# A change to a kernel

A Trainium2 kernel in raw Bass for eight cores. Each change is traced through the code before it is run; then its result is given, and at the end why.

## The inputs

From the reference program:

~~~python
kernel_name = 'mk_seq_preln_d1_jaxref_1024_a17713'
def setup_inputs(seed: int = 0):
    np.random.seed(seed)
    _w = jnp.asarray
    def _L0_attn_setup():
        import jax, jax.numpy as jnp
        import numpy as np
        import math
        N_HEADS = 16
        def _rope_tables(seq_len, head_dim):
            pos = jnp.arange(seq_len, dtype=jnp.float32)
            freqs = jnp.exp(jnp.arange(0, head_dim, 2, dtype=jnp.float32) * (-math.log(10000.0) / head_dim))
            angles = pos[:, None] * freqs[None, :]
            cos_emb = jnp.zeros((seq_len, head_dim), jnp.float32).at[:, 0::2].set(jnp.cos(angles))
            sin_emb = jnp.zeros((seq_len, head_dim), jnp.float32).at[:, 1::2].set(jnp.sin(angles))
            return (cos_emb, sin_emb)
        key = jax.random.key(seed)
        ks = jax.random.split(key, 5)
        B, S, D = (2, 2048, 1024)
        scale = 1.0 / math.sqrt(D)
        return {'x': jax.random.normal(ks[0], (B, S, D), jnp.float32), 'Wq': jax.random.normal(ks[1], (D, D), jnp.float32) * scale, 'Wk': jax.random.normal(ks[2], (D, D), jnp.float32) * scale, 'Wv': jax.random.normal(ks[3], (D, D), jnp.float32) * scale, 'Wo': jax.random.normal(ks[4], (D, D), jnp.float32) * scale}
    _L0_attn_in = _L0_attn_setup()
    def _L0_ffn_setup():
        import jax, jax.numpy as jnp
        import numpy as np
        EPS = 1e-05
        def rmsnorm(x):
            return x * jax.lax.rsqrt(jnp.mean(x * x, axis=-1, keepdims=True) + EPS)
        def act_quant(x):
            scale = 127.0 / jnp.clip(jnp.max(jnp.abs(x), axis=-1, keepdims=True), 1e-05)
            q = jnp.clip(jnp.round(x * scale), -128.0, 127.0) / scale
            return x + jax.lax.stop_gradient(q - x)
        def weight_quant(w):
            scale = 1.0 / jnp.clip(jnp.mean(jnp.abs(w)), 1e-05)
            q = jnp.clip(jnp.round(w * scale), -1.0, 1.0) / scale
            return w + jax.lax.stop_gradient(q - w)
        def bitlinear(x, w, b):
            xq = act_quant(rmsnorm(x))
            wq = weight_quant(w)
            return jnp.einsum('bsd,fd->bsf', xq, wq) + b
        key = jax.random.key(seed)
        k0, k1, k2 = jax.random.split(key, 3)
        B, S, D, F = (2, 8192, 1024, 4096)
        x = jax.random.normal(k0, (B, S, D), dtype=jnp.float32)
        w1 = jax.random.normal(k1, (F, D), dtype=jnp.float32) * (1.0 / np.sqrt(D))
        b1 = jnp.zeros((F,), dtype=jnp.float32)
        w2 = jax.random.normal(k2, (D, F), dtype=jnp.float32) * (1.0 / np.sqrt(F))
        b2 = jnp.zeros((D,), dtype=jnp.float32)
        return {'x': x, 'w1': w1, 'b1': b1, 'w2': w2, 'b2': b2}
    _L0_ffn_in = _L0_ffn_setup()
    _d = {
        "L0_attn_x": _L0_attn_in["x"],
        "L0_attn_Wq": _L0_attn_in["Wq"],
        "L0_attn_Wk": _L0_attn_in["Wk"],
        "L0_attn_Wv": _L0_attn_in["Wv"],
        "L0_attn_Wo": _L0_attn_in["Wo"],
        "L0_ffn_w1": _L0_ffn_in["w1"],
        "L0_ffn_b1": _L0_ffn_in["b1"],
        "L0_ffn_w2": _L0_ffn_in["w2"],
        "L0_ffn_b2": _L0_ffn_in["b2"],
    }
    _x0 = _d["L0_attn_x"]
    _d["L0_attn_x"] = jax.random.normal(jax.random.fold_in(jax.random.key(seed), 1), (4, 4096, 1024), dtype=_x0.dtype)
    del _x0
    return _d
~~~

## The kernel

This version passes the check below. Parts that the changes do not touch are left out, as marked.

~~~python
import math
from contextlib import ExitStack
import numpy as np
import concourse.bass as bass
import concourse.mybir as mybir
from concourse.bass_utils import run_bass_kernel_spmd
F32 = mybir.dt.float32
BF16 = mybir.dt.bfloat16
F16 = mybir.dt.float16
F8 = mybir.dt.float8e4
AF = mybir.ActivationFunctionType
ALU = mybir.AluOpType
AX = mybir.AxisListType.X
B, S, D, FF = 4, 4096, 1024, 4096
TQ = S // 2
NDC = D // 128
NP = 8
NTB = S // 512
NQB = TQ // 512
NKT = S // 128
NBLK = NQB * NP
NIT = NBLK * NKT
NTT = TQ // 128
EPS = 1e-5
RND = 1536.0
SCALE = 0.125
NE = 6
NKC = 9
# ... lines 29 to 40 stand in the diff
        self.slot_step = {}
# ... lines 42 to 47 stand in the diff
        self.rows_out(NTT - 1)
    def share(self, step):
        return RATE + {1: SHIFT, 2: -SHIFT}.get(step % (NKT // 2), 0.0)
    def new_slot(self, kind, t, i, n, cost):
        self.slot[(kind, t, i)] = len(self.slot)
        if self.step < NSTEP:
            for _ in range(n):
                if self.free > 0:
                    self.free -= 1
                    self.burst[self.step] += 1
                    continue
                while self.credit <= 0:
                    self.step += 1
                    self.credit += self.share(self.step)
                if self.step >= NSTEP:
                    return
                self.ops[self.step] += 1
                self.credit -= cost
            self.slot_step[(kind, t, i)] = self.step
# ... lines 67 to 72 stand in the diff
    def rows_out(self, t):
        for hf in range(2):
            self.new_slot("f2", t, hf, 32, 1.0)
    def rows_in(self, t, lo, hi):
        for fc in range(lo, hi):
            self.new_slot("f1", t, fc, 8, 1.0)
    def wo(self, t):
        for hf in range(2):
            self.new_slot("wo", t, hf, 8, 1.0)
    def one_block(self, fb):
        self.not_before((fb + 1) * STEPS + WO_STEP)
        t0 = 4 * fb
        self.wo(t0)
        self.ln[(fb, 0)] = self.step + 2
        if fb == NQB - 1:
            return self.last_block()
# ... lines 89 to 109 stand in the diff
                self.turn(t - 1)
            self.rows_in(t, 4, 8)
            if t + 1 < NTT:
                self.new_slot("t1", t + 1, 0, 8, TR_COST)
            self.rows_out(t - 1)
        self.turn(NTT - 1)
PLAN = Plan()
def build_nc():
    nc = bass.Bass("TRN2", target_bir_lowering=False)
    def din(name, shape):
        return nc.dram_tensor(name, shape, F32, kind="ExternalInput").ap()
# ... lines 121 to 124 left out
    woT = din("woT", [D, D])
    w1T = din("w1T", [D, FF])
    w2T = din("w2T", [FF, D])
    b1r = din("b1r", [1, FF])
    b2r = din("b2r", [1, D])
# ... lines 130 to 133 left out
    y_out = nc.dram_tensor("y", [TQ, D], F32, kind="ExternalOutput").ap()
    kscr = nc.dram_tensor("kscr", [16, 2, 32, S], BF16).ap()
    qscr = nc.dram_tensor("qscr", [16, 2, 32, TQ], BF16).ap()
    vscr = nc.dram_tensor("vscr", [NP, 128, NKT, 128], BF16).ap()
    woscr = nc.dram_tensor("woscr", [D, D], BF16).ap()
    st_all = ExitStack()
    with st_all:
        def mk(stack, name, shape, dtype=F32):
            return stack.enter_context(nc.sbuf_tensor(name, shape, dtype))
        SEMS = [
            "sBAR", "dEYF", "dEYB", "dEYE", "dWk", "dWq", "dWv0", "dWv1", "dCS0",
            "dCS1", "dCS2", "dWOS",
            "dXa0", "dXa1", "dXa2", "dXa3", "dXa4", "dXa5", "dXa6", "dXa7",
            "dA0", "dA1", "dA2", "dA3", "aW1", "vST", "aR", "vZ", "gZ", "pZT", "aZT", "pKQ", "vKR",
            "aKS", "pN", "vN", "pV", "aVE", "dKS0", "dKS1", "dKS2", "dKS3", "dKS4",
# ... lines 149 to 156 stand in the diff
        SM = {n: st_all.enter_context(nc.semaphore(n)) for n in SEMS}
        eye_f = mk(st_all, "eye_f", [128, 128])
        eye_b = mk(st_all, "eye_b", [128, 128], BF16)
        eye_h = mk(st_all, "eye_h", [128, 128], F16)
        ones_f = mk(st_all, "ones_f", [128, 128])
        ones_b = mk(st_all, "ones_b", [128, 32], BF16)
        negG = mk(st_all, "negG", [128, NP])
# ... lines 164 to 189 left out
        Vp = [mk(st_all, "Vp0", [128, NKT, 128], BF16)]
# ... lines 191 to 204 left out
        vst = [mk(st_A, f"vst{i}", [128, NP, 4, 128], BF16) for i in range(NVS)]
# ... lines 206 to 223 left out
        KQ = []
        for kind in ("k", "q"):
            for i in range(4):
                KQ.append((0, kind, i))
# ... lines 228 to 233 left out
        def v_unit(v):
            tb, r = divmod(v, 8)
# ... lines 236 to 238 left out
        def kv_pair(e, b, sem):
            qb, m = divmod(b, NP)
            e.dma_start(out=Kp[b % 2][:],
                        in_=kscr[2 * m:2 * m + 2].rearrange(
                            "h a f s -> (h a f) s")).then_inc(sem, 16)
            e.dma_start(out=Qp[b % 2][:],
                        in_=qscr[2 * m:2 * m + 2, :, :,
                                 qb * 512:(qb + 1) * 512].rearrange(
                            "h a f s -> (h a f) s")).then_inc(sem, 16)
        @block.sync
        def _(e):
            def load_rot(lo, hi, sem):
                e.dma_start(out=cos_s[:, lo:hi], in_=cosT[:, lo:hi]
                            ).then_inc(sem, 16)
                e.dma_start(out=sin_s[:, lo:hi], in_=sinT[:, lo:hi]
                            ).then_inc(sem, 16)
            def store_kq(n):
                tb, kind, i = KQ[n]
                scr = kscr if kind == "k" else qscr
# ... lines 258 to 264 left out
            def store_v(tb, m, sem):
                e.dma_start(out=vscr[m, :, 4 * tb:4 * tb + 4, :],
                            in_=vst[tb % NVS][:, m, :, :]).then_inc(sem, 16)
# ... lines 268 to 284 left out
            for tb in range(1, NTB):
# ... lines 286 to 288 left out
                for i in range(slots):
# ... lines 290 to 293 left out
                    for m in range(NP)[3 * i:3 * i + 3] if slots > 1 else range(NP):
# ... lines 295 to 300 left out
            e.dma_start(out=Vp[0][:, NKT - 4:NKT, :],
                        in_=vscr[0, :, NKT - 4:NKT, :]
                        ).then_inc(SM["dV7"], 16)
            e.wait_ge(SM["aVE"], 8 * NTB)
            for m in range(4, NP):
                store_v(NTB - 1, m, VSEM[1])
            e.wait_ge(VSEM[1], 16 * (NP * 2 + NP - 1))
        @block.gpsimd
        def _(e):
            def load_w(src, dst, sem):
                for hf in range(2):
                    e.dma_start(
                        out=dst[:, 4 * hf:4 * hf + 4, :],
                        in_=src[hf * 512:(hf + 1) * 512, :].rearrange(
                            "(c p) f -> p c f", p=128)).then_inc(sem, 16)
# ... lines 316 to 319 left out
            for hf in range(2):
                e.dma_start(
                    out=wv_b[:, :, hf * 512:(hf + 1) * 512],
                    in_=wvT[:, hf * 512:(hf + 1) * 512].rearrange(
                        "(c p) f -> p c f", p=128)
# ... lines 325 to 330 stand in the diff
                e.tensor_scalar(zb[t % 2][:], xs[t % 8][:],
                                mv[t % 4][:, 0:1], rs[t % 4][:, 0:1],
                                ALU.subtract, ALU.mult
# ... lines 334 to 337 left out
            for i in range(NVS):
                e.wait_ge(VSEM[i], 16 * NP * len(range(i, NTB - 1, NVS)))
            e.dma_start(out=Vp[0][:, 0:NKT - 4, :],
                        in_=vscr[0, :, 0:NKT - 4, :]).then_inc(SM["dP1"], 16)
        @block.vector
        def _(e):
# ... lines 344 to 348 left out
            e.memset(nrnd[:], -RND)
            e.drain().then_inc(SM["vG"], 1)
            def stats(t):
                if t >= NKT:
# ... lines 353 to 362 left out
            def rot(n):
                tb, kind, i = KQ[n]
# ... lines 365 to 367 left out
                elif n == 8:
                    e.wait_ge(SM["dCS1"], 32)
                elif tb == 4:
# ... lines 371 to 374 left out
                e.tensor_tensor(kcs[n % NKC][:, 0, :], bank(n % 2),
                                cos_s[:, sl], ALU.mult)
                e.tensor_tensor(kcs[n % NKC][:, 1, :], bank(n % 2),
                                sin_s[:, sl], ALU.mult
                                ).then_inc(SM["vKR"], 1)
            def normmax(n):
                tb, kind, i = KQ[n]
                dst = knm if kind == "k" else qnm
                e.wait_ge(SM["pN"], n + 1)
                e.reduce_max(dst[:, i, tb:tb + 1], bank(4 + n % 2), axis=AX
                             ).then_inc(SM["vN"], 1)
            def norm_rows0(t):
# ... lines 387 to 389 left out
                e.tensor_scalar(zb[t % 2][:], xs[t][:], mv[t][:, 0:1],
                                rs[t][:, 0:1], ALU.subtract, ALU.mult
# ... lines 392 to 404 left out
            for n in range(8, NKQ):
                tb, kind, i = KQ[n]
                normmax(n - 3)
                rot(n)
                if kind == "k":
# ... lines 410 to 413 left out
            e.reduce_max(kqm[:, 0:4], knm[:], axis=AX)
            e.reduce_max(kqm[:, 4:8], qnm[:], axis=AX)
            e.wait_ge(SM["aW1"], 32)
            e.reduce_sum(w1s1[:], w1sum[:], axis=AX)
            e.drain().then_inc(SM["vG"], 1)
            e.wait_ge(SM["pG"], 1)
            e.reduce_max(g44[:], PS[0:4, 0:256].rearrange(
                "p (a b) -> p a b", b=64), axis=AX)
# ... lines 422 to 437 left out
        def _(e):
# ... lines 439 to 465 left out
            def evac_v(v):
                tb, i, hf = v_unit(v)
                e.wait_ge(SM["pV"], v + 1)
                if v % 8 == 0 and tb >= NVS:
                    e.wait_ge(VSEM[tb % NVS], 16 * NP * (tb // NVS))
# ... lines 471 to 547 left out
        def _(e):
# ... lines 549 to 566 left out
            def proj_kq(n):
                tb, kind, i = KQ[n]
                w = wk_b if kind == "k" else wq_b
                if n in (0, 4):
                    e.wait_ge(SM["dWk" if kind == "k" else "dWq"], 32)
# ... lines 572 to 657 left out
        w2q = mk(st_all, "w2q", [128, 32, D], F8)
        Vp.append(mk(st_all, "Vp1", [128, NKT, 128], BF16))
        Et = [mk(st_all, f"Et{i}", [128, 1024], BF16) for i in range(NE)]
# ... lines 661 to 667 stand in the diff
        b1b = mk(st_all, "b1b", [128, FF])
        b2b = mk(st_all, "b2b", [128, D])
        Dn = mk(st_all, "Dn", [128, 512])
        Cn = mk(st_all, "Cn", [128, 512])
        Tn = mk(st_all, "Tn", [128, 512])
        wgt = mk(st_all, "wgt", [128, 1024], BF16)
        w2sum = mk(st_all, "w2sum", [128, 32])
# ... lines 675 to 679 left out
        s1c = mk(st_all, "s1c", [128, 4])
        k1c = mk(st_all, "k1c", [128, 4])
# ... lines 682 to 686 left out
        s2a = mk(st_all, "s2a", [128, 1])
        mx1 = mk(st_all, "mx1", [128, 1])
        rr = mk(st_all, "rr", [128, 1])
# ... lines 690 to 698 stand in the diff
        def cV(b):
            return bank(6 if b < NP and b % 2 else 4)
        def cD(b):
            return bank(7 if b < NP and b % 2 else 5)
        SLOT = PLAN.slot
        K0 = SLOT[("wo", NTT - 4, 0)]
        TAIL_BANKS = [6 + K0 % 2, 6 + (K0 + 1) % 2, 0, 1, 2, 3, 4, 5]
        TAIL = range(NTT - 4, NTT)
        DONE = {}
        n_act = 0
        for (kind, t, i), k in SLOT.items():
            if kind == "t2" and t in TAIL:
                n_act += 1
                DONE[k] = (SM["aX"], n_act)
# ... lines 713 to 734 stand in the diff
        @block.sync
        def _(e):
            def load_kvq(b):
                if b >= 2:
                    e.wait_ge(SM["pSC"], NKT * (b - 1))
                kv_pair(e, b, DK[b % 2])
                if b >= 2:
                    e.wait_ge(SM["pAV"], NKT * (b - 1))
                e.dma_start(out=Vp[b % 2][:], in_=vscr[b % NP]
# ... lines 744 to 750 stand in the diff
                e.dma_start(out=wo_v.rearrange("p (c f) -> p c f", f=1024)
# ... lines 752 to 812 stand in the diff
                    e.dma_start(out=y1[t % NY][:],
                                in_=x_tm[t * 128:(t + 1) * 128, :]
                                ).then_inc(YL[t % NY], 16)
            def store_y(t):
                e.wait_ge(SM["vOUT"], t + 1)
# ... lines 818 to 824 stand in the diff
                                ).then_inc(SM["gB2"], 1)
                if t >= 1:
                    store_y(t - 1)
# ... lines 828 to 830 left out
            for i in range(NY):
                e.wait_ge(YS[i], 16 * len(range(i, NTT, NY)))
        @block.tensor
        def _(e):
            def score(it):
                b, j = divmod(it, NKT)
# ... lines 837 to 839 left out
                elif j == 0:
# ... lines 841 to 850 left out
            def values(it):
                b, j = divmod(it, NKT)
                E = Et[it % NE]
                if it == 0:
                    e.wait_ge(SM["dP1"], 16)
                elif j == 0:
                    e.wait_ge(DV[b % 2], 16 * ((b + 1) // 2))
                if j == 0:
                    if b >= 2:
                        e.wait_ge(SM["vEV"], b - 1 if b <= NP else b)
                    if b == 4:
                        e.wait_ge(SM["vW2s"], 2)
                e.wait_ge(SM["aEX"], it + 1)
                if it == NKT - 4:
                    e.wait_ge(SM["dV7"], 16)
                for r in range(4):
                    e.matmul(cV(b)[32 * r:32 * r + 32, :],
                             Vp[b % 2][:, j, 32 * r:32 * r + 32],
                             E[:, 512 * (r // 2):512 * (r // 2) + 512],
                             start=(j == 0), stop=(j == NKT - 1),
                             tile_position=(0, 32 * r), skip_group_check=True)
            def sums(it):
                b, j = divmod(it, NKT)
                for r in range(4):
                    E = Et[(it + r % 2) % NE]
                    mm = e.matmul(cD(b)[32 * r:32 * r + 32, :], ones_b[:],
                                  E[:, 512 * (r // 2):512 * (r // 2) + 512],
                                  start=(j == 0), stop=(j == NKT - 2),
# ... lines 879 to 882 left out
            def wait_slot(k):
                if 2 <= k < K0 + 2:
                    e.wait_ge(*DONE[k - 2])
                if k >= K0 + 8:
                    e.wait_ge(*DONE[k - 8])
            def side():
                for fb in range(NQB):
                    e.wait_ge(SM["vCTX"], NP * (fb + 1))
                    e.wait_ge(SM["dWO"], 16 * (fb + 1))
                    for w in range(4):
                        t = 4 * fb + w
                        yield from heads(t)
                        if t == LATE:
# ... lines 896 to 906 stand in the diff
                        yield from turn2(t - 1)
                    yield from ffn1(t, 4, 8)
                    if t + 1 < NTT:
                        yield from turn1(t + 1)
                    for hf in range(2):
                        yield from ffn2(t - 1, hf)
                yield from turn2(NTT - 1)
                for hf in range(2):
                    yield from ffn2(NTT - 1, hf)
            def product(t, out, rows, w, start, stop):
                if t >= LATE:
# ... lines 918 to 926 left out
            def heads(t):
                w = t % 4
                for hf in range(2):
                    k = SLOT[("wo", t, hf)]
                    wait_slot(k)
                    for m in range(NP):
                        mm = product(
                            t, xbank(k), ctx[:, m, w * 128:(w + 1) * 128],
                            wo_v[:, m * 1024 + hf * 512:
                                 m * 1024 + hf * 512 + 512],
                            m == 0, m == NP - 1)
                        if m == NP - 1:
                            mm.then_inc(SM["pX"], 1)
                        yield
            def turn1(t):
                k = SLOT[("t1", t, 0)]
                e.wait_ge(SM["vQ1"], t + 1)
                wait_slot(k)
                for c in range(NDC):
                    mm = e.transpose(
                        xbank(k).bitcast(F16)[:, c * 128:(c + 1) * 128],
                        q1s[:, c * 128:(c + 1) * 128], eye_h[:])
                    if c == NDC - 1:
# ... lines 950 to 959 stand in the diff
                    for c in range(NDC):
                        mm = product(
                            t, xbank(k), q1f[:, c, :],
                            w1q[:, c, fc * 512:(fc + 1) * 512],
                            c == 0, c == NDC - 1)
                        if c == NDC - 1:
                            mm.then_inc(SM["pX"], 1)
                        yield
            def turn2(t):
                for q in range(4):
                    k = SLOT[("t2", t, q)]
                    e.wait_ge(SM["vQ2"], 4 * t + q + 1)
                    wait_slot(k)
# ... lines 973 to 989 stand in the diff
                    mm = product(
                        t, xbank(k), q2t(t)[:, fc, :],
                        w2q[:, fc, hf * 512:(hf + 1) * 512],
                        fc == 0, fc == 31)
                    if fc == 31:
                        mm.then_inc(SM["pX"], 1)
                    yield
            units = side()
            score(0)
            for p in range(NSTEP):
                s = p % (NKT // 2)
                if p < STEPS:
                    its = range(2 * p - 2, 2 * p) if p else range(0)
                elif s == 1:
# ... lines 1004 to 1006 left out
                if p > STEPS:
                    score(2 * p)
                if p != STEPS:
# ... lines 1010 to 1014 left out
                if p < STEPS:
                    score(2 * p + 2)
                if p == STEPS - 1:
                    score(2 * p + 3)
                for _ in range(PLAN.burst[p] + PLAN.ops[p]):
                    next(units)
                if p == 58:
                    e.wait_ge(SM["vW2s"], 1)
                    e.wait_ge(SM["vEV"], 3)
                    e.matmul(bank(4)[:, 0:1], ones_f[:], w2s1[:], start=True,
                             stop=True, skip_group_check=True
                             ).then_inc(SM["pW2s"], 1)
# ... lines 1027 to 1029 left out
            for _ in units:
                pass
        @block.scalar
        def _(e):
            def ln_chain(fb, part):
                w = slice(1, 4) if part else slice(0, 1)
                e.wait_ge(SM["vLN"], 2 * fb + part + 1)
# ... lines 1037 to 1041 left out
            def gelu(t):
                for hf in range(2):
                    e.wait_ge(*DONE[SLOT[("f1", t, 4 * hf + 3)]])
                    hh = hs(t, hf * 2048, 2048)
# ... lines 1046 to 1053 left out
            for it in range(NIT):
                p = it // 2
                m = (it // NKT) % NP
                if p >= STEPS and it % 2 == 0:
                    for (fb, part), step in PLAN.ln.items():
                        if p == step:
                            ln_chain(fb, part)
                    for t in range(NTT - 4):
                        if p == PLAN.gelu[t]:
                            gelu(t)
                        if p == PLAN.rms[t]:
# ... lines 1065 to 1068 left out
                e.activation(Et[it % NE][:], Sp[it % 2], AF.Exp,
# ... lines 1070 to 1073 left out
            for t in TAIL:
                gelu(t)
                for q in range(4):
                    e.drain()
                    e.activation(Et[q][:], hs(t, q * 1024, 1024),
# ... lines 1079 to 1081 left out
                for q in range(4):
                    k = SLOT[("t2", t, q)]
                    e.wait_ge(SM["pX"], k + 1)
                    if q == 0:
                        e.wait_ge(SM["pX"], SLOT[("f2", t - 2, 1)] + 1)
                    e.activation(q2t(t)[:, 8 * q:8 * q + 8, :],
                                 xbank(k).bitcast(F16).rearrange(
# ... lines 1089 to 1092 left out
        def _(e):
            def ctx_copy(b):
                e.wait_ge(SM["pAV"], NKT * (b + 1))
# ... lines 1096 to 1103 left out
                e.drain()
                e.tensor_tensor(Dn[:], Dn[:], Tn[:], ALU.add)
                e.drain()
            def ctx_recip(hf):
# ... lines 1108 to 1120 stand in the diff
                        e.drain()
                        e.reduce_sum(w2s1[:], w2sum[:], axis=AX
                                     ).then_inc(SM["vW2s"], 1)
                    return
                if g < 64:
                    c, q = divmod(g - 32, 4)
                    dst = w1q[:, c, q * 1024:(q + 1) * 1024]
                    th, nth = thr1, nthr1
                else:
# ... lines 1130 to 1139 stand in the diff
                e.wait_ge(SM["pW2s"], 1)
                e.tensor_scalar(a2m[:], bank(4)[:, 0:1], 1.0 / (D * FF), 1e-5,
                                ALU.mult, ALU.max)
                e.drain().then_inc(SM["vW2s"], 1)
                e.tensor_scalar(a2q[:], a2m[:], 1.0 / 127.0, None, ALU.mult)
                e.tensor_scalar(thr2[:], a2m[:], 0.5, None, ALU.mult)
                e.tensor_scalar(nthr2[:], a2m[:], -0.5, None, ALU.mult)
                e.drain()
            def ln_stats(t, w):
                yt = y1[t % NY]
# ... lines 1150 to 1152 left out
                e.reduce_max(mxn[:, w, 0:1], yt[:], axis=AX)
                e.tensor_reduce(mxn[:, w, 1:2], yt[:], AX, ALU.min)
                e.drain()
                e.bn_aggr(lnmv[:, w, :], bs2[:])
            def ln_scales(fb, part):
                w = slice(1, 4) if part else slice(0, 1)
                e.drain()
                e.tensor_tensor(tA[:, w], mxn[:, w, 0], lnmv[:, w, 0],
                                ALU.subtract)
                e.tensor_tensor(tB[:, w], lnmv[:, w, 0], mxn[:, w, 1],
                                ALU.subtract)
                e.drain()
                e.tensor_tensor(tA[:, w], tA[:, w], tB[:, w], ALU.max)
                e.wait_ge(SM["aLN"], 2 * fb + part + 1)
                e.drain()
                e.tensor_tensor(tA[:, w], tA[:, w], r2[:, w], ALU.mult)
# ... lines 1169 to 1172 left out
                e.tensor_scalar(c1o[:, w], tA[:, w], a1q[:, 0:1], None,
                                ALU.mult)
                e.drain()
                e.scalar_tensor_tensor(s1c[:, w], r2[:, w], 127.0, tB[:, w],
                                       ALU.mult, ALU.mult)
                e.drain()
                e.tensor_tensor(tA[:, w], lnmv[:, w, 0], s1c[:, w], ALU.mult)
                e.drain()
                e.tensor_scalar(k1c[:, w], tA[:, w], -1.0, RND, ALU.mult,
                                ALU.add)
                e.drain()
# ... lines 1184 to 1206 stand in the diff
                             apply_absolute_value=True)
            def h_sums(t):
                if t in TAIL:
                    e.wait_ge(SM["aSQ"], t - TAIL[0] + 1)
                e.drain()
                e.reduce_sum(s2a[:], ss4[:], axis=AX).then_inc(SM["vSS"], 1)
                e.reduce_max(mx1[:], hm[:], axis=AX)
            def h_scales(t):
                e.wait_ge(SM["aRR"], t + 1)
                e.drain()
                e.tensor_scalar(am2[:], mx1[:], rr[:, 0:1], 1e-5, ALU.mult,
                                ALU.max)
                e.drain()
                e.tensor_scalar(c2o[t % 2][:], am2[:], a2q[:, 0:1], None,
                                ALU.mult)
                e.reciprocal(am2[:], am2[:])
                e.drain()
                e.scalar_tensor_tensor(s2c[:], rr[:], 127.0, am2[:], ALU.mult,
                                       ALU.mult)
# ... lines 1226 to 1242 stand in the diff
                    yh = y1[t % NY][:, i * 512:(i + 1) * 512]
                    if i == 0:
                        e.wait_ge(YL[t % NY], 16 * (t // NY + 1))
                    e.wait_ge(SM["pX"], k + 1)
                    e.tensor_tensor(yh, xbank(k), yh, ALU.add
                                    ).then_inc(SM["vX"], 1)
                    if i == 1:
                        e.drain()
                        ln_stats(t, t % 4)
                        if t % 4 in (0, 3):
                            e.drain().then_inc(SM["vLN"], 1)
                elif kind == "t1":
# ... lines 1255 to 1260 stand in the diff
                    e.wait_ge(SM["pX"], k + 1)
                    e.scalar_tensor_tensor(
                        hs(t, i * 512, 512), xbank(k),
                        c1o[:, t % 4:t % 4 + 1],
                        b1b[:, i * 512:(i + 1) * 512], ALU.mult,
                        ALU.add).then_inc(SM["vX"], 1)
# ... lines 1267 to 1270 left out
            def norm_rows(fb, part):
                ln_scales(fb, part)
                if part == 0:
                    quant1(4 * fb)
# ... lines 1275 to 1278 left out
            def ffn2_out(t, hf):
                k = SLOT[("f2", t, hf)]
                yh = y1[t % NY][:, hf * 512:(hf + 1) * 512]
                if hf == 0:
                    e.wait_ge(SM["gB2"], t + 1)
                e.wait_ge(SM["pX"], k + 1)
                e.scalar_tensor_tensor(yh, xbank(k), c2o[t % 2][:, 0:1], yh,
                                       ALU.mult, ALU.add
                                       ).then_inc(SM["vX"], 1)
# ... lines 1288 to 1290 left out
            for p in range(NIT // 2):
                qb, ls = divmod(p, STEPS)
                s = p % (NKT // 2)
                if p >= NKT // 2:
                    b = p // (NKT // 2) - 1
                    if s == 1:
# ... lines 1297 to 1323 stand in the diff
                        quant_rows(t)
                    if p == PLAN.rms[t] + 2:
                        quant2(t, 2)
                        quant2(t, 3)
# ... lines 1328 to 1331 left out
            for u in SLOT:
                if u in PLAN.slot_step:
                    continue
                kind, t, i = u
                if kind == "f2" and i == 0 and t < NTT - 1:
                    h_stats(t + 1, 0)
                    h_stats(t + 1, 1)
                    h_sums(t + 1)
# ... lines 1340 to 1346 stand in the diff
        barrier_all()
    return nc
def _rope_tables():
    pos = np.arange(S, dtype=np.float32)
# ... lines 1351 to 1357 left out
def kernel(L0_attn_x, L0_attn_Wq, L0_attn_Wk, L0_attn_Wv, L0_attn_Wo,
# ... lines 1359 to 1380 left out
    def own_first(a, qh, axis):
        lo, hi = np.split(a, 2, axis=axis)
        pair = (hi, lo) if qh else (lo, hi)
        return np.ascontiguousarray(np.concatenate(pair, axis=axis))
# ... lines 1385 to 1388 left out
    for c in range(8):
        b, qh = c // 2, c % 2
        in_maps.append({
            "x_tm": own_first(x[b], qh, 0),
            "wqE": wqE_h, "wkE": wkE_h, "wvT": wvT_h, "woT": woT_h,
            "w1T": w1T_h, "w2T": w2T_h, "b1r": b1r_h, "b2r": b2r_h,
# ... lines 1395 to 1403 left out
~~~

## The check

Each version is built for the chip and then run in the instruction-level simulator with its race detector on. The run must end, and the outputs must be finite and agree with the reference within bounds. A version can fail by a data race, a semaphore race, a deadlock, NaN or inf, wrong values, a read of memory that it has not written, or a refusal by the build. The simulator fills memory that was never written with NaN and refuses most reads of bytes that still belong to an earlier tile.

## Change 1, to the kernel above

~~~diff
--- before.py
+++ after.py
@@ -29,12 +29,15 @@
 NVS = 3
 NY = 5
 STEPS = NP * NKT // 2
-RATE = 5.0
+RATE = 4.25
 SHIFT = 3.6
-TR_COST = 0.4
+TR_COST = 0.26
 WO_STEP = 5
-BURST = 26
+BURST = 28
 NSTEP = NQB * STEPS
+NCH = 96
+NEARLY = 80
+LATE_STEP = STEPS + 14
 class Plan:
     def __init__(self):
         self.slot = {}
@@ -42,6 +45,7 @@
         self.ops = [0] * NSTEP
         self.burst = [0] * NSTEP
         self.ln, self.gelu, self.rms = {}, {}, {}
+        self.stat = {}
         self.step, self.credit, self.free = STEPS, 0.0, 0
         for fb in range(NQB):
             self.one_block(fb)
@@ -67,6 +71,8 @@
     def not_before(self, step):
         if self.step < step:
             self.step, self.credit = step, self.share(step)
+    def after_copy(self, step):
+        return step + 1 if step % (NKT // 2) == 0 else step
     def turn(self, t):
         for k in range(4):
             self.new_slot("t2", t, k, 8, TR_COST)
@@ -89,21 +95,32 @@
         for t in range(t0 + 1, t0 + 4):
             self.wo(t)
         self.ln[(fb, 1)] = self.step + 1
+        self.new_slot("t1", t0, 0, 8, TR_COST)
+        if t0:
+            self.turn(t0 - 1)
         for t in range(t0, t0 + 4):
-            self.rows_in(t, 0, 8)
+            self.rows_in(t, 0, 2)
+            if t > t0:
+                self.turn(t - 1)
+            self.rows_in(t, 2, 8)
+            if t < t0 + 3:
+                self.new_slot("t1", t + 1, 0, 8, TR_COST)
             g = self.step + 1
-            self.gelu[t], self.rms[t] = g, g + 6
+            s0 = self.after_copy(g + 1)
+            s1 = self.after_copy(s0 + 1)
+            self.gelu[t], self.stat[t], self.rms[t] = g, (s0, s1), s1 + 3
             self.not_before(g)
             if t:
                 self.free = BURST
                 self.rows_out(t - 1)
-            self.not_before(g + 10)
-        assert self.rms[t0 + 3] + 3 < (fb + 2) * STEPS, self.rms
+            self.not_before(self.rms[t] + 3)
+        assert self.rms[t0 + 3] + 4 < (fb + 2) * STEPS, self.rms
     def last_block(self):
         t0 = NTT - 4
         self.new_slot("t1", t0, 0, 8, TR_COST)
         for t in range(t0 + 1, NTT):
             self.wo(t)
+        self.turn(t0 - 1)
         for t in range(t0, NTT):
             self.rows_in(t, 0, 4)
             if t > t0:
@@ -149,8 +166,8 @@
             "dKS5", "dKS6", "dKS7", "dKS8", "dKS9",
             "dVS0", "dVS1", "dVS2", "dVS7", "dV7", "dP0", "dP1", "dHB", "vG", "pG", "aG",
             "dK0", "dK1", "dV0", "dV1", "pSC", "aEX", "pAV", "vEV", "vCTX",
-            "dB", "dWs0", "dWs1", "dWs2", "dWs3", "vWq", "vW2s", "pW2s",
-            "dWO", "dT1", "dT2a", "dT2b", "dXr0", "dXr1", "dXr2", "dXr3", "dXr4", "dXr5",
+            "dB1", "dB2", "dWs0", "dWs1", "dWs2", "dWs3", "dWx0", "dWx1", "vWq", "vW2s", "pW2s",
+            "dWO", "dXr0", "dXr1", "dXr2", "dXr3", "dXr4", "dXr5",
             "pX", "vX", "aX", "aSQ", "vLN", "aLN", "vQ1", "gB2", "aGE", "vSS", "aRR",
             "vQ2", "vOUT", "dY0", "dY1", "dY2", "dY3", "dY4", "dY5",
         ]
@@ -325,6 +342,8 @@
                 ).then_inc(SM["dWv0" if hf == 0 else "dWv1"], 16)
             e.dma_start(out=eye_h[:], in_=eyef).then_inc(SM["dEYE"], 16)
             for t in range(4, NKT):
+                if t == 16:
+                    e.dma_start(out=woscr, in_=woT).then_inc(SM["dWOS"], 16)
                 e.wait_ge(SM["aR"], t + 1)
                 if t >= 2:
                     e.wait_ge(SM["pZT"], t - 1)
@@ -661,7 +680,7 @@
         h = mk(st_all, "h", [128, FF])
         q1s = mk(st_all, "q1s", [128, D], F16)
         q1f = mk(st_all, "q1f", [128, NDC, 128], BF16)
-        q2s = [mk(st_all, f"q2s{i}", [128, 1024], F16) for i in range(2)]
+        q2s = [mk(st_all, f"q2s{i}", [128, 1024], F16) for i in range(4)]
         q2f = mk(st_all, "q2f", [128, 32, 128], BF16)
         y1 = [mk(st_all, f"y1_{i}", [128, D]) for i in range(NY)]
         ctx = mk(st_all, "ctx", [128, NP, 512], BF16)
@@ -690,9 +709,16 @@
         am2 = mk(st_all, "am2", [128, 1])
         s2c = mk(st_all, "s2c", [128, 1])
         c2o = [mk(st_all, f"c2o{i}", [128, 1]) for i in range(2)]
+        wx = [b2b, y1[NY - 1]]
         wst = [h[:, i * 1024:(i + 1) * 1024] for i in range(4)]
         wo_v = h.ap().bitcast(BF16)
         WSEM = [SM[f"dWs{i}"] for i in range(4)]
+        XWSEM = [SM[f"dWx{i}"] for i in range(2)]
+        def chunk_home(g):
+            if g < NEARLY:
+                return wst[g % 4], WSEM[g % 4], 16 * (g // 4 + 1)
+            i = g - NEARLY
+            return wx[i % 2][:], XWSEM[i % 2], 16 * (i // 2 + 1)
         YL = [SM[f"dXr{i}"] for i in range(NY)]
         YS = [SM[f"dY{i}"] for i in range(NY)]
         Sp = [PS[:, 0:1024], PS[:, 1024:2048]]
@@ -713,22 +739,14 @@
             else:
                 DONE[k] = (SM["vX"], k + 1 - n_act)
         hk = [Kp[i].ap().bitcast(F32) for i in range(2)]
-        qe = [Et[i].ap().bitcast(F16) for i in (4, 5)]
         def spare(t):
             return t in TAIL and t % 2 == 1
         def hs(t, lo, n):
             if spare(t):
                 return hk[lo // 2048][:, lo % 2048:lo % 2048 + n]
             return h[:, lo:lo + n]
-        def q2row(t, q):
-            if t in TAIL and q >= 2:
-                return qe[q - 2]
-            return q2s[q % 2][:]
         def q2t(t):
             return Vp[0] if spare(t) else q2f
-        q1b = q1s.ap().bitcast(BF16)
-        q2b = [x.ap().bitcast(BF16) for x in q2s]
-        DT2 = [SM["dT2a"], SM["dT2b"]]
         LATE = TAIL[0]
         def xbank(k):
             return bank(6 + k % 2 if k < K0 else TAIL_BANKS[(k - K0) % 8])
@@ -744,7 +762,7 @@
                             ).then_inc(DV[b % 2], 16)
             def load_wo(fb):
                 if fb == 0:
-                    e.wait_ge(SM["vWq"], 96)
+                    e.wait_ge(SM["vWq"], NEARLY)
                     e.wait_ge(SM["dWOS"], 16)
                 else:
                     e.wait_ge(SM["vQ2"], 4 * 4 * fb)
@@ -752,61 +770,40 @@
                             [:, 0:NDC, :],
                             in_=woscr.rearrange("(c p) f -> p c f", p=128)
                             ).then_inc(SM["dWO"], 16)
-            def flip1(t):
-                e.wait_ge(SM["vQ1"], t + 1)
-                if t:
-                    e.wait_ge(SM["pX"], SLOT[("f1", t - 1, 7)] + 1)
-                e.dma_start_transpose(q1f[:], q1b).then_inc(SM["dT1"], 16)
-            def flip2(t, q):
-                e.wait_ge(SM["vQ2"], 4 * t + q + 1)
-                if t and q == 0:
-                    e.wait_ge(SM["pX"], SLOT[("f2", t - 1, 1)] + 1)
-                e.dma_start_transpose(q2f[:, 8 * q:8 * q + 8, :], q2b[q % 2]
-                                      ).then_inc(DT2[q % 2], 16)
             load_kvq(1)
             for p in range(NSTEP):
                 b, s = divmod(p, NKT // 2)
                 if s == 0 and 1 <= b < NBLK - 1:
                     load_kvq(b + 1)
-                    if b == 1:
+                    if b == 5:
                         e.dma_start(out=b1b[:], in_=b1r.partition_broadcast(128)
-                                    ).then_inc(SM["dB"], 16)
-                        e.dma_start(out=b2b[:], in_=b2r.partition_broadcast(128)
-                                    ).then_inc(SM["dB"], 16)
+                                    ).then_inc(SM["dB1"], 16)
                 if p == STEPS - 1:
                     load_wo(0)
-                if p == PLAN.ln[(p // STEPS - 1, 0)] if p >= STEPS else False:
-                    flip1(4 * (p // STEPS - 1))
-                for t in range(LATE):
-                    if p == PLAN.gelu[t] and t % 4 < 3:
-                        flip1(t + 1)
-                    if p == PLAN.rms[t]:
-                        flip2(t, 0)
-                        flip2(t, 1)
+                for t in range(3, LATE, 4):
                     if p == PLAN.rms[t] + 2:
-                        flip2(t, 2)
-                        flip2(t, 3)
-                    if p == PLAN.rms[t] + 3 and t % 4 == 3:
                         load_wo(t // 4 + 1)
         @block.gpsimd
         def _(e):
-            for g in range(96):
+            def load_chunk(g):
+                dst, sem, _ = chunk_home(g)
+                if g < 32 or g >= 64:
+                    c = g % 32
+                    e.dma_start(out=dst, in_=w2T[c * 128:(c + 1) * 128, :]
+                                ).then_inc(sem, 16)
+                else:
+                    c, q = divmod(g - 32, 4)
+                    e.dma_start(out=dst,
+                                in_=w1T[c * 128:(c + 1) * 128,
+                                        q * 1024:(q + 1) * 1024]
+                                ).then_inc(sem, 16)
+            for g in range(NEARLY):
                 if g >= 4:
                     e.wait_ge(SM["vWq"], g - 3)
-                if g == 64:
-                    e.dma_start(out=woscr, in_=woT).then_inc(SM["dWOS"], 16)
-                if g < 32 or g >= 64:
-                    c = g % 32
-                    e.dma_start(out=wst[g % 4],
-                                in_=w2T[c * 128:(c + 1) * 128, :]
-                                ).then_inc(WSEM[g % 4], 16)
-                else:
-                    c, q = divmod(g - 32, 4)
-                    e.dma_start(out=wst[g % 4],
-                                in_=w1T[c * 128:(c + 1) * 128,
-                                        q * 1024:(q + 1) * 1024]
-                                ).then_inc(WSEM[g % 4], 16)
+                load_chunk(g)
             def load_x(fb):
+                if fb == 1:
+                    e.wait_ge(SM["vWq"], NCH)
                 for t in range(4 * fb, 4 * fb + 4):
                     if t >= NY:
                         e.wait_ge(YS[t % NY], 16 * (t // NY))
@@ -818,7 +815,14 @@
                 e.dma_start(out=y_out[t * 128:(t + 1) * 128, :],
                             in_=y1[t % NY][:]).then_inc(YS[t % NY], 16)
             load_x(0)
-            e.wait_ge(SM["dB"], 32)
+            for g in range(NEARLY, NCH):
+                if g >= NEARLY + 2:
+                    e.wait_ge(SM["vWq"], g - 1)
+                load_chunk(g)
+            e.wait_ge(SM["vWq"], NCH)
+            e.dma_start(out=b2b[:], in_=b2r.partition_broadcast(128)
+                        ).then_inc(SM["dB2"], 16)
+            e.wait_ge(SM["dB2"], 16)
             for t in range(NTT):
                 e.wait_ge(SM["vQ1"], t + 1)
                 e.tensor_tensor(y1[t % NY][:], y1[t % NY][:], b2b[:], ALU.add
@@ -896,11 +900,20 @@
                             yield from turn1(t)
                     if fb == NQB - 1:
                         break
+                    yield from turn1(4 * fb)
+                    if fb:
+                        yield from turn2(4 * fb - 1)
                     for t in range(4 * fb, 4 * fb + 4):
-                        yield from ffn1(t, 0, 8)
+                        yield from ffn1(t, 0, 2)
+                        if t % 4:
+                            yield from turn2(t - 1)
+                        yield from ffn1(t, 2, 8)
+                        if t % 4 < 3:
+                            yield from turn1(t + 1)
                         if t:
                             for hf in range(2):
                                 yield from ffn2(t - 1, hf)
+                yield from turn2(LATE - 1)
                 for t in TAIL:
                     yield from ffn1(t, 0, 4)
                     if t > LATE:
@@ -950,10 +963,9 @@
                         mm.then_inc(SM["pX"], 1)
                     yield
             def ffn1(t, lo, hi):
-                if t >= LATE:
-                    e.wait_ge(*DONE[SLOT[("t1", t, 0)]])
-                else:
-                    e.wait_ge(SM["dT1"], 16 * (t + 1))
+                e.wait_ge(*DONE[SLOT[("t1", t, 0)]])
+                if t == 0:
+                    e.wait_ge(SM["vWq"], 64)
                 for fc in range(lo, hi):
                     k = SLOT[("f1", t, fc)]
                     wait_slot(k)
@@ -973,17 +985,15 @@
                     for c in range(8):
                         mm = e.transpose(
                             xbank(k).bitcast(F16)[:, c * 128:(c + 1) * 128],
-                            q2row(t, q)[:, c * 128:(c + 1) * 128], eye_h[:])
+                            q2s[q][:, c * 128:(c + 1) * 128], eye_h[:])
                         if c == 7:
                             mm.then_inc(SM["pX"], 1)
                         yield
             def ffn2(t, hf):
                 if hf == 0:
-                    if t >= LATE:
-                        e.wait_ge(*DONE[SLOT[("t2", t, 3)]])
-                    else:
-                        e.wait_ge(DT2[0], 32 * (t + 1))
-                        e.wait_ge(DT2[1], 32 * (t + 1))
+                    e.wait_ge(*DONE[SLOT[("t2", t, 3)]])
+                if t == 0 and hf == 0:
+                    e.wait_ge(SM["vWq"], NCH)
                 k = SLOT[("f2", t, hf)]
                 wait_slot(k)
                 for fc in range(32):
@@ -1108,13 +1118,17 @@
                 e.reciprocal(Dn[:, hf * 256:(hf + 1) * 256],
                              Dn[:, hf * 256:(hf + 1) * 256])
             def ctx_mult(b):
+                if b % NP == 0 and b:
+                    e.wait_ge(SM["pX"],
+                              SLOT[("wo", 4 * (b // NP) - 1, 1)] + 1)
                 e.drain()
                 e.tensor_tensor(ctx[:, b % NP, :], Cn[:], Dn[:], ALU.mult
                                 ).then_inc(SM["vCTX"], 1)
             def w_chunk(g):
-                e.wait_ge(WSEM[g % 4], 16 * (g // 4 + 1))
+                src, sem, landed = chunk_home(g)
+                e.wait_ge(sem, landed)
                 if g < 32:
-                    e.reduce_sum(w2sum[:, g:g + 1], wst[g % 4], axis=AX,
+                    e.reduce_sum(w2sum[:, g:g + 1], src, axis=AX,
                                  apply_absolute_value=True
                                  ).then_inc(SM["vWq"], 1)
                     if g == 31:
@@ -1130,10 +1144,9 @@
                     dst = w2q[:, g - 64, :]
                     th, nth = thr2, nthr2
                 e.drain()
-                e.tensor_scalar(wgt[:], wst[g % 4], nth[:, 0:1], None,
-                                ALU.is_lt)
-                e.drain()
-                e.scalar_tensor_tensor(dst, wst[g % 4], th[:, 0:1], wgt[:],
+                e.tensor_scalar(wgt[:], src, nth[:, 0:1], None, ALU.is_lt)
+                e.drain()
+                e.scalar_tensor_tensor(dst, src, th[:, 0:1], wgt[:],
                                        ALU.is_gt, ALU.subtract,
                                        saturate=False).then_inc(SM["vWq"], 1)
             def w2_scale():
@@ -1184,23 +1197,16 @@
             def quant1(t):
                 w = t % 4
                 e.drain()
-                if t:
-                    e.wait_ge(SM["dT1"], 16 * min(t, LATE))
-                q = e.tensor_scalar(q1s[:], y1[t % NY][:], s1c[:, w:w + 1],
-                                    k1c[:, w:w + 1], ALU.mult, ALU.add)
-                if t < LATE:
-                    e.drain()
-                    q = e.tensor_scalar(q1b, q1s[:], RND, None, ALU.subtract)
-                q.then_inc(SM["vQ1"], 1)
+                e.tensor_scalar(q1s[:], y1[t % NY][:], s1c[:, w:w + 1],
+                                k1c[:, w:w + 1], ALU.mult, ALU.add
+                                ).then_inc(SM["vQ1"], 1)
             def h_stats(t, hf):
                 e.wait_ge(SM["aGE"], 2 * t + hf + 1)
                 e.drain()
                 for q in range(2) if t not in TAIL else ():
                     hq = h[:, hf * 2048 + q * 1024:hf * 2048 + (q + 1) * 1024]
-                    if t and hf == 0:
-                        e.wait_ge(DT2[q], 32 * t)
-                    e.scalar_tensor_tensor(q2s[q][:], hq, 1.0, hq, ALU.mult,
-                                           ALU.mult,
+                    e.scalar_tensor_tensor(q2s[2 * hf + q][:], hq, 1.0, hq,
+                                           ALU.mult, ALU.mult,
                                            accum_out=ss4[:, 2 * hf + q:
                                                          2 * hf + q + 1])
                 e.reduce_max(hm[:, hf:hf + 1], hs(t, hf * 2048, 2048), axis=AX,
@@ -1226,17 +1232,11 @@
                 e.drain()
             def quant2(t, q):
                 e.drain()
-                if t > LATE and q == 0:
+                if t and q == 0:
                     e.wait_ge(SM["pX"], SLOT[("t2", t - 1, 3)] + 1)
-                if t <= LATE and q < (4 if t < LATE else 2) and t + q // 2:
-                    e.wait_ge(DT2[q % 2], 32 * t + 16 * (q // 2))
-                r = e.tensor_scalar(q2row(t, q), hs(t, q * 1024, 1024),
-                                    s2c[:, 0:1], RND, ALU.mult, ALU.add)
-                if t < LATE:
-                    e.drain()
-                    r = e.tensor_scalar(q2b[q % 2], q2row(t, q), RND, None,
-                                        ALU.subtract)
-                r.then_inc(SM["vQ2"], 1)
+                e.tensor_scalar(q2s[q][:], hs(t, q * 1024, 1024), s2c[:, 0:1],
+                                RND, ALU.mult, ALU.add
+                                ).then_inc(SM["vQ2"], 1)
             def evac(kind, t, i):
                 k = SLOT[(kind, t, i)]
                 if kind == "wo":
@@ -1255,6 +1255,13 @@
                     e.wait_ge(SM["pX"], k + 1)
                     e.tensor_scalar(
                         q1f[:], xbank(k).bitcast(F16).rearrange(
+                            "p (c q) -> p c q", q=128), RND, None,
+                        ALU.subtract).then_inc(SM["vX"], 1)
+                elif kind == "t2":
+                    e.wait_ge(SM["pX"], k + 1)
+                    e.tensor_scalar(
+                        q2f[:, 8 * i:8 * i + 8, :],
+                        xbank(k).bitcast(F16).rearrange(
                             "p (c q) -> p c q", q=128), RND, None,
                         ALU.subtract).then_inc(SM["vX"], 1)
                 elif kind == "f1":
@@ -1297,27 +1304,30 @@
                         ctx_copy(b)
                     if s in (2, 3):
                         ctx_recip(s - 2)
-                    if s == 4:
+                    if s == (7 if b % NP == 0 and b else 4):
                         ctx_mult(b)
                 if qb == 0:
-                    while g < 96 and 4 * g < 3 * (ls + 1):
+                    while g < NEARLY and 8 * g < 5 * (ls + 1):
                         w_chunk(g)
                         g += 1
                     if ls == 60:
                         w2_scale()
                     continue
                 if p == STEPS:
-                    e.wait_ge(SM["dB"], 32)
+                    e.wait_ge(SM["dB1"], 16)
                 for u, step in PLAN.slot_step.items():
                     if step == p:
                         evac(*u)
                 for (fb, part), step in PLAN.ln.items():
                     if p == step:
                         norm_rows(fb, part)
+                while g < NCH and 5 * (g - NEARLY) <= 2 * (p - LATE_STEP):
+                    w_chunk(g)
+                    g += 1
                 for t in range(NTT - 4):
-                    if p == PLAN.gelu[t] + 1:
+                    if p == PLAN.stat[t][0]:
                         h_stats(t, 0)
-                    if p == PLAN.gelu[t] + 2:
+                    if p == PLAN.stat[t][1]:
                         h_stats(t, 1)
                         h_sums(t)
                     if p == PLAN.rms[t]:
@@ -1340,7 +1350,7 @@
                     quant_rows(t + 1)
                     quant2(t + 1, 2)
                     quant2(t + 1, 3)
-                if kind != "t2":
+                if kind != "t2" or t < LATE:
                     evac(*u)
                 if kind == "wo" and i == 1 and t in (NTT - 4, NTT - 1):
                     norm_rows(NQB - 1, int(t == NTT - 1))
~~~

### Trace

1. The diff, in order:
 - Constants: RATE 4.25, TR_COST 0.26, BURST 28, NCH/NEARLY/LATE_STEP. The Plan gains `stat`, and every row gets t1/t2 slots.
 - Semaphores: dB, dT1, dT2a, dT2b leave; dB1, dB2, dWx0, dWx1 enter, so the count is unchanged.
 - The woscr cast copy moves to the earlier gpsimd loop at t == 16.
 - q2s grows from 2 to 4 tiles. `wx` borrows b2b and y1[4] for chunks 80..95. `qe`, `q1b`, `q2b` and all DMA transposes go.
 - SP loses the flips; load_wo moves to rms+2; b1b loads at b == 5.
 - gpsimd splits its chunk loop and loads b2b late.
 - PE calls turn1/turn2 for all rows.
 - Vector: ctx_mult waits on pX and moves to s = 7 for the first head; quant1, h_stats and quant2 lose DT waits; t2 evacuation is added; chunk pacing changes.

2. Does the slot order in the Plan match the PE generator? Plan: four wo, t1(t0), turn(t0-1), then per row f1 0..1, turn(t-1) if t > t0, f1 2..7, t1(t+1), f2(t-1). `side()` yields turn1(4fb), turn2(4fb-1), ffn1(0,2), turn2, ffn1(2,8), turn1, ffn2: identical, with 8, 8 and 32 yields per slot. In the last block, `self.turn(t0 - 1)` follows the wo slots, and `yield from turn2(LATE - 1)` follows the heads loop. They match.

3. Does the Plan's assert hold?
 - fb 0 starts at step 133. 64 wo ops at 4.25 end at 147, t1 at 148, f1(0) at 163, t1(1) at 164. Then gelu 165, stat (166,167), rms 170, resume at 173.
 - Row 1 costs 16+8.32+48+2.08 = 74.4 and ends at 190: gelu 191, stat (193,194) since 192 is a multiple of 16, rms 197. f2(0) pays for 36 ops beyond the burst and ends at 199; resume at 200.
 - Row 2 ends at 217: rms 223, f2 until 226. Row 3 ends at 243: rms 249, and 249+4 = 253 < 256.
 - fb 1 starts at 261 and has extra turn2 and f2 work. f1(4)/t1(5) end at 293, rms[4] 299; rms[5] 325, rms[6] 351, row 7 ends at 371, rms[7] 377. 381 < 384. fb 2 is the same 128 later: 509 < 512.
 - fb 3 begins at 517, past NSTEP, so its slots go to the tail.
 The assert holds.

4. Chunk pacing. `8 * g < 5 * (ls + 1)`: g = 31 runs at ls 49, before PE's p == 58 and w2_scale at ls 60. g = 64 runs at ls 102, after thr2. g = 79 runs at ls 126, so all 80 finish in the first 128 steps. load_wo(0) overwrites h only after `vWq >= NEARLY`; the h-backed chunks are 0..79. g = 80 runs at p 142 and g = 95 at p 180.

5. Could b2b or y1[4] be overwritten early? Chunk 80 goes to b2b and 81 to y1[4]; load_x(0) touches only y1[0..3]. Chunk 82 waits vWq >= 81, which chunk 80's last read increments. XWSEM targets are 16 to 128 with one DMA per slot in flight. b2r loads after vWq >= 96 and dB2 is awaited before gpsimd adds it. load_x(1) waits vWq >= 96 before refilling y1[4].

6. Could that gpsimd wait deadlock? f2(0) evacuation needs gB2 >= 1, which comes after chunk 95. Vector reaches chunk 95 at p 180, while f2(0) starts at 191. PE's `vWq >= NCH` before ffn2(0) is met by then, and its fills wait on nothing later. No cycle.

7. q1s lost its dT1 wait. turn1(t) reads it; quant1(t+1) writes it. The call for non-first rows lies in left-out lines. The already working tail issues turn1(t+1) straight after f1(t,4..7), and the printed parts of evac and norm_rows leave that call within the f1 evacuation. Every f1(t) evacuation waits a pX issued after turn1(t), and matmuls complete in program order by the Trainium skill's TensorE page. For first rows, quant1(4fb) follows the vector's own t1 evacuation of row 4fb-1. q1f is rewritten only after t1(t+1)'s pX, behind ffn1(t,7).

8. q2s lost DT2. h_stats(t) uses all four tiles as scratch. It runs after f1(t,7) is evacuated, and PE issued turn2(t-1) before f1(t,2), so those reads are complete. quant2 also waits `SLOT[("t2", t - 1, 3)] + 1`. Drains separate scratch writes from quant2. In the tail, the squares go to Et[0..3], and q2s[2..3] replace Et[4..5] under the same pX wait.

9. q2f: evacuation of t2(t) waits its pX, issued after ffn2(t-1). ffn2(t) waits `DONE` of t2(t,3). For row 12, ACT writes q2f after a t2(12) pX that is later than f2(11). DONE counts ACT only for TAIL rows; the vector evacuates rows below LATE, row 11 through the changed final `if`. The vX count agrees with k+1-n_act.

10. h: f1(t+1) evacuates no earlier than rms[t]+3, while quant2(t,3) runs at rms[t]+2; the drain that opens each later quant2 covers the reads of quant2(t,0..2), and PE's vQ2 wait in turn2(t), issued before f1(t+1,2), with VectorE's pX wait covers that of quant2(t,3). load_wo(fb) waits vQ2 >= 16*fb, so the last h read is over. turn2(4fb-1) then reads q2s, not h.

11. ctx_mult for b = 8 runs at step 151 and waits wo(3,1), issued at 147. b = 16: 279 against 275; b = 24: 407 against 403. No cycle, and ctx[:,0] is protected. Cn and Dn are consumed before the next ctx_copy at s = 1.

12. Cross-waits in a step: ACT at gelu waits f1(t,7), evacuated by g-1. vSS comes at rms-3. quant_rows at rms waits on ACT at the same step, after that step's evacuations, so PE's DONE[k-2] waits still progress. turn2(t-1) follows resume at rms+3, after quant2.

13. Operands: F16 transposes into F16-viewed banks 6/7 and VectorE reads from PSUM are the forms the tail already used, with unit step and even length. cV/cD use banks 4/5 from b = 8, so 6/7 are free. Subtracting RND on evacuation gives exact integers. The woscr copy casts on gpsimd, which the DMA page permits, and dWOS is still awaited.

14. Space: q2s adds 4096 bytes. Visible and inferred tiles: w1q and w2q 65536, Vp 16384, Kp/Qp 18432, Et 12288, h 16384, q1s/q1f 4096, q2s/q2f 16384, y1 20480, ctx 8192, b1b/b2b 20480, Dn/Cn/Tn 6144, wgt 2048, eyes and ones about 1600. That is about 208448, plus perhaps 1300 for small tiles, against about 212,800. Some declarations are left out, so this is an estimate, but it fits.

15. No failure was found. The riskiest new accesses are the q2s scratch writes, closed by the f1(t,7) pX wait and quant2's t2 wait, and the borrowed b2b/y1[4], closed by `vWq >= NCH`. The residual doubts are the space total and left-out lines. The forecast is a pass.

Verdict before the run: it passes the check (chance of passing: 82 in 100).

### Result

The version passed the check.

## Why change 1 passed

A near version deadlocked:

~~~text
DeadlockException: Deadlock detected!
simulate(): machine quiescent with 5 timeline(s) still parked — deadlock:
  Core 0: PE waits for DVE, DVE waits for PE.
  Core 0: PE is stuck at I-7604 (EventSemaphore, just before kernel.py:988): vX (Sem187) is 18 and must be >= 19. DVE I-26770 (TensorScalarPtr, kernel.py:1271) would add 1, but comes 1 instruction after I-26769, where DVE is stuck; 233 more instructions would add to it.
  Core 0: DVE is stuck at I-26769 (EventSemaphore, just before kernel.py:1271): pX (Sem186) is 18 and must be >= 19. PE I-7632 (Matmult, kernel.py:988) would add 1, but comes 28 instructions after I-7604, where PE is stuck; 289 more instructions would add to it.
[cut]
~~~

From that version to this one:

~~~diff
--- before.py
+++ after.py
@@ -914,6 +914,4 @@
                             for hf in range(2):
                                 yield from ffn2(t - 1, hf)
-                        if t % 4 < 3:
-                            yield from turn2(t)
                 yield from turn2(LATE - 1)
                 for t in TAIL:
@@ -1353,5 +1351,5 @@
                     quant2(t + 1, 2)
                     quant2(t + 1, 3)
-                if kind != "t2":
+                if kind != "t2" or t < LATE:
                     evac(*u)
                 if kind == "wo" and i == 1 and t in (NTT - 4, NTT - 1):
~~~

The easiest break was PE's issue order in `side()`. Before the tail, `wait_slot(k)` makes PE wait `DONE[k - 2]`, and VectorE evacuates in plan order, waiting `pX` >= k + 1 for slot k, so PE must yield slots in exactly the order `new_slot` numbers them. This rule comes from the code. Here it does: after `t1(1)` (slot 17) come `f1(1,0)` and `f1(1,1)` (18, 19) from `yield from ffn1(t, 0, 2)`, then `t2(0,0)` (20) from `yield from turn2(t - 1)`.

The near version also had `if t % 4 < 3:` / `yield from turn2(t)` after row 0, issuing slot 20 before 18. PE passed its `vQ2` wait and needed `DONE[18]`, `vX` >= 19. VectorE, having finished slots 0 to 17, needed `pX` >= 19 for `f1(1,0)`, whose matmuls came after that call. Both counts stood at 18, as the message prints; PE's next `pX` increment lay 28 instructions past its stop. The removed lines also issued those turns twice.

The other difference, `if kind != "t2" or t < LATE:`, makes VectorE evacuate `t2(11)`. Its four slots fall past `NSTEP`, outside `slot_step`. Without them `vX` would stay short and PE's waits likely hang later (not run). The simulator's pass says nothing about the chip.

The trace in hindsight. The forecast was right. Step 2 decided it by comparing plan order with generator order; step 9 covered `t2(11)` with "row 11 through the changed final `if`".

Step 3 has one false count, "f2 until 226". From step 218, eight shares through 225 give 8 × 4.25 + 3.6 = 37.6, above the 35 spent before the last of 36 paid operations, so f2 ends at 225. `not_before` still starts row 3 at 226, and the rest of step 3 stands.

Step 7 rested on the left-out call of `quant1` for non-first rows, and step 14 on left-out declarations. The result settles the space doubt, since the build accepted the kernel, and no race was reported on q1s.

To carry over. When a change adds slots to a hand-numbered schedule whose waits use slot numbers, list the first slots in plan order, producer yield order and consumer order, and check that every slot, including those past the planned steps, is issued once and evacuated once.
